# A change to a kernel

A Trainium2 kernel in raw Bass. Each change is traced through the code before it is run; then its result is given, and at the end why.

## The inputs

From the reference program:

~~~python
kernel_name = 'mk_xattn_ffn_d1_seqx_r8_160c64'
~~~

The reference program's inputs, by name, type and shape:

~~~text
x: float32 [4, 256, 256]
ctx_1024: float32 [4, 256, 128]
L0_xattn_Wq: float32 [128, 128]
L0_xattn_bq: float32 [128]
L0_xattn_Wk: float32 [128, 128]
L0_xattn_bk: float32 [128]
L0_ffn_gate_w: float32 [8, 256]
L0_ffn_w_gate: float32 [8, 128, 256]
L0_ffn_w_up: float32 [8, 128, 256]
L0_ffn_w_down: float32 [8, 256, 128]
L0_ffn_sh_gate: float32 [256, 256]
L0_ffn_sh_up: float32 [256, 256]
L0_ffn_sh_down: float32 [256, 256]
L0_ffn_se_gate_w: float32 [1, 256]
~~~

## The kernel

This version passes the check below. Lines that stand in the diff are not repeated here, as marked.

~~~python
from contextlib import ExitStack
import numpy as np
import concourse.bass as bass
from concourse import mybir
P = 128
B = 4
L = 256
D = 128
E = 8
LT = L // P
KT = L // P
HB = 2
HT = HB * LT
N = HB * L
UNITS = E + 2
# ... lines 16 to 22 stand in the diff
F32R = mybir.dt.float32r
I32 = mybir.dt.int32
U32 = mybir.dt.uint32
ALU = mybir.AluOpType
ACT = mybir.ActivationFunctionType
AX = mybir.AxisListType
def xattn_moe_kernel(nc, proj, x, router, ffn, out):
    with ExitStack() as ctx:
        def sb(name, shape, dt=F32):
            return ctx.enter_context(nc.sbuf_tensor(name, shape, dt))
        def sem(name):
            return ctx.enter_context(nc.semaphore(name))
        bank = [ctx.enter_context(nc.psum_tensor(f"bank{i}", [P, 512], F32)) for i in range(8)]
        gate_ps, up_ps, comb_ps = bank[0], bank[1], bank[2]
        acc_ps = bank[3:5]
        proj_sb = sb("proj_sb", [P, 2 + 2 * D + B * L])
# ... lines 39 to 52 stand in the diff
        mv = sb("mv", [P, B * LT, 2])
        veps = sb("veps", [P, B * LT])
        seed = sb("seed", [P, B * LT], I32)
        yy = sb("yy", [P, B * LT])
        rstd = sb("rstd", [P, B * LT])
        xc = sb("xc", [P, B * LT, L])
        xcT = sb("xcT", [P, B, KT, L])
        nmax = sb("nmax", [P, B * LT])
        psums = sb("psums", [P, B * LT])
        rsum = sb("rsum", [P, B * LT])
        pexp = sb("pexp", [P, B, LT, L])
        probT = sb("probT", [P, B, KT, L])
        x1 = sb("x1", [P, B * LT, L])
        stats2 = sb("stats2", [P, B * LT, 6])
        mv2 = sb("mv2", [P, B * LT, 2])
        rstd2 = sb("rstd2", [P, B * LT])
        xn = xc
        x1T = sb("x1T", [P, KT, B * L])
        xnT_hi = sb("xnT_hi", [P, KT, B * L], F32R)
        xnT_lo = sb("xnT_lo", [P, KT, B * L], F32R)
        score = sb("score", [P, HT, R])
        top = sb("top", [P, HT, 8])
        topi = sb("topi", [P, HT, 8], U32)
        margin = sb("margin", [P, HT, 2])
        tanh_sb = sb("tanh_sb", [P, HT, 2])
        unread, unread_in = sb("unread", [P, 1]), sb("unread_in", [P, 1])
        share = sb("share", [P, HT, 3])
        pick0 = sb("pick0", [P, HT, E])
# ... lines 81 to 99 stand in the diff
        xc_ready, xcT_ready, xcT_stored = sem("xc_ready"), sem("xcT_ready"), sem("xcT_stored")
        energy_ready, nmax_ready, exp_ready = sem("energy_ready"), sem("nmax_ready"), sem("exp_ready")
        prob_ready, probT_ready, probT_stored = sem("prob_ready"), sem("probT_ready"), sem("probT_stored")
        xm_ready, x1_ready, xn_ready = sem("xm_ready"), sem("x1_ready"), sem("xn_ready")
        xnT_ready, xnT_hi_ready, xnT_lo_ready = sem("xnT_ready"), sem("xnT_hi_ready"), sem("xnT_lo_ready")
# ... lines 105 to 110 stand in the diff
        act_hi_ready, act_lo_ready = sem("act_hi_ready"), sem("act_lo_ready")
        out_ready, out_stored = sem("out_ready"), sem("out_stored")
        dve_step = sem("dve_step")
        bq, bk = proj_sb[:, 0:1], proj_sb[:, 1:2]
# ... lines 115 to 128 stand in the diff
            return SCORE_BANK[h][:, 0:HT * 2 * R].rearrange("p (t r) -> p t r", t=HT)
        def w_of(w, g, kind, k):
            c = (kind * KT + k) * P
            return w[:, g % UNITS, c:c + P]
# ... lines 133 to 144 stand in the diff
            sp.wait_ge(out_stored, 16 * 2 * KT)
        @block.gpsimd
        def _(pool):
            def center(b):
                pool.wait_ge(mean_ready, b + 1)
                for i in range(b * LT, (b + 1) * LT):
                    last = pool.tensor_scalar(xc[:, i, :], x_sb[:, i, :], mv[:, i, 0:1], None, ALU.subtract)
                last.then_inc(xc_ready, 1)
            pool.memset(zeros[:], 0.0).then_inc(pool_step, 1)
            pool.wait_ge(pool_step, 1)
            pool.affine_select(out=ident[:], in_=zeros[:], compare_op=ALU.not_equal, fill=1.0, base=0,
                               pattern=[[-1, P]], channel_multiplier=1)
            pool.iota(iota8[:], pattern=[[0, HT], [1, E]], base=0, channel_multiplier=0,
# ... lines 158 to 188 stand in the diff
            def load_table(func):
                act.activation(unread[:], unread_in[:], func)
            def exps(b):
                act.wait_ge(nmax_ready, b + 1)
                for t in range(LT):
                    i = b * LT + t
                    last = act.activation(pexp[:, b, t, :], tiles(E_BANK[b])[:, t, :], ACT.Exp,
                                          bias=nmax[:, i:i + 1], accum_out=psums[:, i:i + 1])
                last.then_inc(exp_ready, 1)
            def store_probT(b):
                act.wait_ge(probT_ready, b + 1)
                act.copy(probT[:, b], tiles(PT_BANK[b])).then_inc(probT_stored, 1)
            def store_xnT_hi(b):
                act.wait_ge(xnT_ready, b + 1)
                act.copy(xnT_hi[:, :, b * L:(b + 1) * L], tiles(XNT_BANK[b])).then_inc(xnT_hi_ready, 1)
            def store_x1T(b):
                act.wait_ge(x1T_ready, b + 1)
                act.copy(x1T[:, :, b * L:(b + 1) * L], tiles(X1T_BANK[b])).then_inc(x1T_stored, 1)
            def routing_tanh(h):
                act.wait_ge(margin_ready, h + 1)
# ... lines 209 to 233 stand in the diff
                    act.wait_ge(weighted_ready, g - 1)
                act.activation(silu_sb[:, g % 2, :], gate_ps[:, :], ACT.Silu).then_inc(silu_ready, 1)
                if g == 0:
                    for step, i in between[0]:
                        step(i)
                act.wait_ge(act_ready, g + 1)
# ... lines 240 to 248 stand in the diff
            def then(ins):
                count[0] += 1
                ins.then_inc(dve_step, 1)
                dve.wait_ge(dve_step, count[0])
            def rsqrt(y, var, n0, n1):
                v, s, t = veps[:, n0:n1], seed[:, n0:n1], yy[:, n0:n1]
                then(dve.tensor_scalar(v, var, EPS, None, ALU.add))
                then(dve.tensor_scalar(s, v.bitcast(I32), 1, None, ALU.logical_shift_right))
                then(dve.tensor_scalar(y.bitcast(I32), s, -1.0, RSQRT_SEED, ALU.mult, ALU.add))
                for a, c in ((-RSQRT_A, RSQRT_A * RSQRT_B), (-0.5, 1.5)):
# ... lines 259 to 267 stand in the diff
                then(last)
                for i in range(b * LT, (b + 1) * LT):
                    last = dve.bn_aggr(m[:, i, :], st[:, i, :])
                return last
            def norm1_moments(b):
                dve.wait_ge(x_in[min(b, 2)], 16)
                moments(x_sb, stats, mv, b).then_inc(mean_ready, 1)
            def norm1_scale(h):
# ... lines 276 to 286 stand in the diff
                               negate=True).then_inc(nmax_ready, 1)
            def normalise(b):
                dve.wait_ge(exp_ready, b + 1)
                then(dve.reciprocal(rsum[:, b * LT:(b + 1) * LT], psums[:, b * LT:(b + 1) * LT]))
                for t in range(LT):
                    i = b * LT + t
                    last = dve.tensor_scalar(pexp[:, b, t, :], pexp[:, b, t, :], rsum[:, i:i + 1], None, ALU.mult)
                last.then_inc(prob_ready, 1)
            def add_attention(b):
                dve.wait_ge(xm_ready, b + 1)
                for t in range(LT):
                    i = b * LT + t
                    last = dve.scalar_tensor_tensor(x1[:, i, :], tiles(XM_BANK[b])[:, t, :], rstd[:, i:i + 1],
                                                    x_sb[:, i, :], ALU.mult, ALU.add)
                last.then_inc(x1_ready, 1)
            def norm2_moments(b):
                dve.wait_ge(x1_ready, b + 1)
                then(moments(x1, stats2, mv2, b))
            def norm2_scale(h):
                n0, n1 = h * HT, (h + 1) * HT
                rsqrt(rstd2[:, n0:n1], mv2[:, n0:n1, 1], n0, n1)
            def norm2(h):
                for i in range(h * HT, (h + 1) * HT):
                    last = dve.tensor_scalar(xn[:, i, :], x1[:, i, :], mv2[:, i, 0:1], rstd2[:, i:i + 1],
                                             ALU.subtract, ALU.mult)
                    if i % LT == LT - 1:
                        last.then_inc(xn_ready, 1)
            def store_xnT_lo(b):
                dve.wait_ge(xnT_hi_ready, b + 1)
                cols = slice(b * L, (b + 1) * L)
                dve.tensor_tensor(xnT_lo[:, :, cols], tiles(XNT_BANK[b]), xnT_hi[:, :, cols].bitcast(F32),
                                  ALU.subtract).then_inc(xnT_lo_ready, 1)
            def top_two(h):
                dve.wait_ge(score_ready, h + 1)
                then(dve.tensor_reduce(score[:], scores_of(h).rearrange("p t (i r) -> p t r i", i=2), AX.X, ALU.add))
                for t in range(HT):
                    dve.max(top[:, t, :], score[:, t, 0:E])
                then(dve.tensor_copy(margin[:, :, 1], score[:, :, E]))
                dve.tensor_tensor(margin[:, :, 0], top[:, :, 0], top[:, :, 1],
                                  ALU.subtract).then_inc(margin_ready, 1)
                for t in range(HT):
                    last = dve.max_index(topi[:, t, :], top[:, t, :], score[:, t, 0:E])
                then(last)
            def combine(h):
                for i, pick in enumerate((pick0, pick1)):
                    dve.tensor_tensor(pick[:], iota8[:], topi[:, :, i:i + 1].broadcast_to([P, HT, E]), ALU.is_equal)
                dve.wait_ge(tanh_ready, h + 1)
                dve.tensor_scalar(share[:, :, 0:2], tanh_sb[:], 0.5, 0.5, ALU.mult, ALU.add)
                then(dve.tensor_scalar(share[:, :, 2], tanh_sb[:, :, 0], -0.5, 0.5, ALU.mult, ALU.add))
                for i, pick in ((0, pick0), (2, pick1)):
                    last = dve.tensor_tensor(pick[:], pick[:], share[:, :, i:i + 1].broadcast_to([P, HT, E]), ALU.mult)
# ... lines 338 to 346 stand in the diff
                for k in range(KT):
                    rows = x1T[:, k, h * N:(h + 1) * N]
                    dve.tensor_tensor(rows, acc_ps[k][:, :], rows, ALU.add).then_inc(out_ready, 1)
# ... lines 350 to 368 stand in the diff
                store_xnT_lo(b)
            for b in range(HB, B):
                normalise(b)
# ... lines 372 to 386 stand in the diff
                dve.wait_ge(act_hi_ready, g + 1)
                dve.tensor_tensor(act_lo[:, g % 2, :], act_sb[:], act_hi[:, g % 2, :].bitcast(F32),
                                  ALU.subtract).then_inc(act_lo_ready, 1)
                for step, i in between.get(g, []):
                    step(i)
# ... lines 392 to 411 stand in the diff
                                     start=True, stop=True)
                last.then_inc(energy_ready, 1)
            def transpose_xc(b):
                pe.wait_ge(xc_ready, b + 1)
                transpose4(tiles(XCT_BANK[b]), xc[:, b * LT:(b + 1) * LT, :]).then_inc(xcT_ready, 1)
            def transpose_prob(b):
                pe.wait_ge(prob_ready, b + 1)
                transpose4(tiles(PT_BANK[b]), pexp[:, b]).then_inc(probT_ready, 1)
            def attend(b):
                pe.wait_ge(xcT_stored, b + 1)
                pe.wait_ge(probT_stored, b + 1)
                for t in range(LT):
                    for k in range(KT):
                        last = pe.matmul(tiles(XM_BANK[b])[:, t, :], xcT[:, b, k, t * P:(t + 1) * P],
                                         probT[:, b, k, :], start=(k == 0), stop=(k == KT - 1))
                last.then_inc(xm_ready, 1)
            def warm_up(n):
                for _ in range(n):
                    pe.matmul(comb_ps[:, :], warm[:, 0:P], warm[:], start=True, stop=True)
            def transpose_xn(b):
                pe.wait_ge(xn_ready, b + 1)
                transpose4(tiles(XNT_BANK[b]), xn[:, b * LT:(b + 1) * LT, :]).then_inc(xnT_ready, 1)
            def transpose_x1(b):
                transpose4(tiles(X1T_BANK[b]), x1[:, b * LT:(b + 1) * LT, :]).then_inc(x1T_ready, 1)
            def route(h):
                pe.wait_ge(router_split, 1)
                pe.wait_ge(xnT_lo_ready, (h + 1) * HB)
                for t in range(HT):
                    cols = slice(h * N + t * P, h * N + (t + 1) * P)
                    parts = [(a, k) for k in range(KT) for a in (xnT_lo, xnT_hi)]
                    for i, (a, k) in enumerate(parts):
                        last = pe.matmul(scores_of(h)[:, t, :], a[:, k, cols],
                                         router_parts[:, k].rearrange("p i r -> p (i r)"),
                                         start=(i == 0), stop=(i == len(parts) - 1))
                last.then_inc(score_ready, 1)
            def transpose_comb(h):
                pe.wait_ge(comb_ready, h + 1)
                for t in range(HT):
                    last = pe.transpose(COMBT_BANK[h][:, t * P:(t + 1) * P], comb_parts[:, t, :].bitcast(F32),
# ... lines 451 to 461 stand in the diff
                parts = [(w, a, k) for w, a in ((ffn_hi, xnT_hi), (ffn_lo, xnT_hi), (ffn_hi, xnT_lo))
                         for k in range(KT)]
                for i, (w, a, k) in enumerate(parts):
                    if i == 4:
                        pe.wait_ge(xnT_lo_ready, (g // UNITS + 1) * HB)
                    last = pe.matmul(ps[:, :], w_of(w, g, kind, k), a[:, k, cols],
                                     start=(i == 0), stop=(i == len(parts) - 1))
# ... lines 469 to 475 stand in the diff
                                     (((ffn_hi, act_lo),), act_lo_ready)):
                    pe.wait_ge(ready, g + 1)
                    for k in range(KT):
                        for w, a in parts:
                            last = pe.matmul(acc_ps[k][:, :], w_of(w, g, 2, k), a[:, g % 2, :],
                                             start=(g % UNITS == 0 and w is ffn_hi and a is act_hi),
                                             stop=(g % UNITS == UNITS - 1 and a is act_lo))
# ... lines 483 to 499 stand in the diff
            energy(3)
            warm_up(WARM)
            transpose_xn(0)
# ... lines 503 to 521 stand in the diff
                    pe.wait_ge(x1_ready, 4)
                elif (step, b) == (transpose_x1, 3):
# ... lines 524 to 550 stand in the diff
                    for b in range(HB):
                        transpose_x1(b)
                for step, i in between.get(g, []):
                    before_second(step, i)
                    step(i)
                if g >= 1:
                    down(g - 1)
            down(2 * UNITS - 1)
def kernel(x, ctx_1024, L0_xattn_Wq, L0_xattn_bq, L0_xattn_Wk, L0_xattn_bk, L0_ffn_gate_w, L0_ffn_w_gate,
           L0_ffn_w_up, L0_ffn_w_down, L0_ffn_sh_gate, L0_ffn_sh_up, L0_ffn_sh_down, L0_ffn_se_gate_w):
    import concourse.bacc as bacc
    from concourse.bass_utils import run_bass_kernel_spmd
    def rows(a):
        return np.asarray(a, dtype=np.float32)
    ctxT = rows(ctx_1024).reshape(B * L, D).T
    proj = np.concatenate([rows(L0_xattn_bq)[:, None], rows(L0_xattn_bk)[:, None], rows(L0_xattn_Wq).T,
                           rows(L0_xattn_Wk).T, ctxT], axis=1)
    router = np.concatenate([rows(L0_ffn_gate_w), rows(L0_ffn_se_gate_w), np.zeros((1, L), np.float32)], axis=0)
    router = router.T.reshape(KT, P, R).transpose(1, 0, 2)
    def hidden_blocks(experts, shared):
        w = np.concatenate([rows(experts), rows(shared).reshape(2, P, L)], axis=0)
        return w.reshape(UNITS, P, KT, P).transpose(0, 3, 2, 1).reshape(UNITS, P, KT * P)
    down = np.concatenate([rows(L0_ffn_w_down), rows(L0_ffn_sh_down).reshape(L, 2, P).transpose(1, 0, 2)], axis=0)
    ffn = np.concatenate([hidden_blocks(L0_ffn_w_gate, L0_ffn_sh_gate), hidden_blocks(L0_ffn_w_up, L0_ffn_sh_up),
                          down.transpose(0, 2, 1)], axis=2)
    nc = bacc.Bacc("TRN2", target_bir_lowering=False, num_devices=1)
    arrays = {"proj": proj, "x": rows(x).reshape(B * LT, P, L), "router": router, "ffn": ffn}
    arrays = {name: np.ascontiguousarray(a) for name, a in arrays.items()}
    args = [nc.dram_tensor(name, a.shape, F32, kind="ExternalInput").ap() for name, a in arrays.items()]
    out = nc.dram_tensor("out", (KT, P, B * L), F32, kind="ExternalOutput").ap()
    xattn_moe_kernel(nc, *args, out)
    result = run_bass_kernel_spmd(nc, [arrays], core_ids=[0]).results[0]["out"]
    return np.ascontiguousarray(result.reshape(L, B, L).transpose(1, 2, 0))
~~~

## The check

Each version is built for the chip and then run in the instruction-level simulator with its race detector on. The run must end, and the outputs must be finite and agree with the reference within bounds. A version can fail by a data race, a semaphore race, a deadlock, NaN or inf, wrong values, a read of memory that it has not written, or a refusal by the build. The simulator fills memory that was never written with NaN and refuses most reads of bytes that still belong to an earlier tile. The race detector takes semaphore waits and drains, with what follows from them, as order. Queue order serves between TensorE's matmuls and transposes, except in the row-tile case below; on another engine it does not order a compute instruction's write after an earlier compute instruction's read, whatever the distance. It also counts as data races, when nothing orders them, two engines on one PSUM bank and 32-partition quadrant, reads included; two matmuls from different row tiles of one tiling mode into one bank and quadrant; and two Pool instructions in which different Q7 cores both read or both write the same 16 partitions, the cores being counted from each operand's start partition. A wait on an engine's compute instruction covers its earlier compute instructions. Most reads of SBUF or PSUM bytes last written under another tensor's name are refused, padding included.

## Change 1, to the kernel above

~~~diff
--- before.py
+++ after.py
@@ -16,7 +16,11 @@
 R = E + 2
 WU = 3 * KT * P
 EPS = 1e-5
-WARM = 10
+WARM = 14
+SPLIT0 = 3
+DIRECT = 3
+SLOTS = 4
+ROWS = 32
 RSQRT_SEED = float(0x5F1FFFF9)
 RSQRT_A, RSQRT_B = 0.703952253, 2.38924456
 F32 = mybir.dt.float32
@@ -39,14 +43,14 @@
         x_sb = sb("x_sb", [P, B * LT, L])
         router_sb = sb("router_sb", [P, KT, R])
         router_parts = sb("router_parts", [P, KT, 2, R], F32R)
-        ffn_sb = sb("ffn_sb", [P, UNITS, WU])
+        ffn_sb = sb("ffn_sb", [P, SLOTS, WU])
         ffn_hi = sb("ffn_hi", [P, UNITS, WU], F32R)
         ffn_lo = sb("ffn_lo", [P, UNITS, WU], F32R)
         ident = sb("ident", [P, P])
         zeros = sb("zeros", [P, P])
         warm = sb("warm", [P, N], mybir.dt.bfloat16)
         iota8 = sb("iota8", [P, HT, E])
-        select = sb("select", [P, E + 1, P], F32R)
+        select = sb("select", [P, DIRECT, P], F32R)
         qT = sb("qT", [P, B * L])
         kT = sb("kT", [P, B * L])
         stats = sb("stats", [P, B * LT, 6])
@@ -81,19 +85,22 @@
         pick1 = sb("pick1", [P, HT, E])
         comb = sb("comb", [P, HT, E + 1])
         comb_parts = sb("comb_parts", [P, HT, P], F32R)
-        combT = sb("combT", [P, 2, N], F32R)
+        combT = sb("combT", [P, N], F32R)
+        comb_rows = sb("comb_rows", [P, 2, N])
+        comb_all = sb("comb_all", [P, E + 1, N])
         silu_sb = sb("silu_sb", [P, 2, N])
         weighted = sb("weighted", [P, N])
         act_sb = sb("act_sb", [P, N])
         act_hi = sb("act_hi", [P, 2, N], F32R)
         act_lo = sb("act_lo", [P, 2, N], F32R)
-        proj_in = [sem("proj_in0"), sem("proj_in1")]
+        proj_in = [sem("proj_in0"), sem("proj_in1"), sem("proj_in23")]
         x_in = [sem("x_in0"), sem("x_in1"), sem("x_in23")]
         router_in = sem("router_in")
         ffn_in = [sem(f"ffn_in{u}") for u in range(UNITS)]
         const_ready = sem("const_ready")
         pool_step = sem("pool_step")
         router_split = sem("router_split")
+        ffn_hi_ready = sem("ffn_hi_ready")
         ffn_split = sem("ffn_split")
         warm_ready, mean_ready = sem("warm_ready"), sem("mean_ready")
         qk_ready, q_stored, k_stored = sem("qk_ready"), sem("q_stored"), sem("k_stored")
@@ -105,6 +112,8 @@
         x1T_ready, x1T_stored = sem("x1T_ready"), sem("x1T_stored")
         score_ready, margin_ready, tanh_ready = sem("score_ready"), sem("margin_ready"), sem("tanh_ready")
         comb_ready, combT_ready, combT_stored = sem("comb_ready"), sem("combT_ready"), sem("combT_stored")
+        rows_stored = sem("rows_stored")
+        comb_in = [sem(f"comb_in{e}") for e in range(E + 1)]
         cb_ready, gate_ready, up_ready, down_ready = (sem("cb_ready"), sem("gate_ready"), sem("up_ready"),
                                                       sem("down_ready"))
         silu_ready, weighted_ready, act_ready = sem("silu_ready"), sem("weighted_ready"), sem("act_ready")
@@ -115,14 +124,17 @@
         wqT, wkT = proj_sb[:, 2:2 + D], proj_sb[:, 2 + D:2 + 2 * D]
         C0 = 2 + 2 * D
         ctxT = proj_sb[:, C0:C0 + B * L]
+        Q_BANK = [bank[3], bank[0], bank[3]]
+        K_BANK = [bank[4], bank[2], bank[4]]
         E_BANK = [bank[6], bank[1], bank[3], bank[4]]
-        XCT_BANK = [bank[5], bank[0], bank[6], bank[7]]
-        PT_BANK = [bank[7], bank[2], bank[7], bank[5]]
+        XCT_BANK = [bank[5], bank[0], bank[7], bank[3]]
+        PT_BANK = [bank[7], bank[2], bank[4], bank[5]]
         XM_BANK = [bank[5], bank[0], bank[5], bank[6]]
         XNT_BANK = [bank[6], bank[1], bank[7], bank[5]]
         X1T_BANK = [bank[7], bank[2], bank[6], bank[7]]
         SCORE_BANK = [bank[5], bank[5]]
         COMBT_BANK = [bank[6], bank[6]]
+        CTX = [(0, L), (L, N), (N, B * L)]
         def tiles(ps):
             return ps[:, :].rearrange("p (t n) -> p t n", t=2)
         def scores_of(h):
@@ -133,12 +145,20 @@
         block = ctx.enter_context(nc.Block())
         @block.sync
         def _(sp):
-            sp.dma_start(proj_sb[:, 0:C0 + N], proj[:, 0:C0 + N]).then_inc(proj_in[0], 16)
-            sp.dma_start(proj_sb[:, C0 + N:], proj[:, C0 + N:]).then_inc(proj_in[1], 16)
+            for i, (c0, c1) in enumerate(((0, C0 + L), (C0 + L, C0 + N), (C0 + N, C0 + B * L))):
+                sp.dma_start(proj_sb[:, c0:c1], proj[:, c0:c1]).then_inc(proj_in[i], 16)
             sp.dma_start(router_sb[:], router).then_inc(router_in, 16)
             for u in range(UNITS):
-                sp.dma_start(ffn_sb[:, u, :], ffn[u]).then_inc(ffn_in[u], 16)
+                if u >= SLOTS:
+                    sp.wait_ge(ffn_split, u - SLOTS + 1)
+                sp.dma_start(ffn_sb[:, u % SLOTS, :], ffn[u]).then_inc(ffn_in[u], 16)
             for h in range(2):
+                sp.wait_ge(rows_stored, h + 1)
+                for e in range(0 if h else DIRECT, E + 1):
+                    if h:
+                        sp.wait_ge(weighted_ready, e + 1 if e < E else UNITS)
+                    sp.dma_start(comb_all[:, e, :], comb_rows[ROWS + e:ROWS + e + 1, h:h + 1, :]
+                                 .broadcast_to([1, P, N])).then_inc(comb_in[e], 16)
                 for k in range(KT):
                     sp.wait_ge(out_ready, h * KT + k + 1)
                     sp.dma_start(out[k, :, h * N:(h + 1) * N], x1T[:, k, h * N:(h + 1) * N]).then_inc(out_stored, 16)
@@ -158,31 +178,40 @@
                       allow_small_or_imprecise_dtypes=True).then_inc(const_ready, 1)
             for b in range(HB):
                 center(b)
+            pool.wait_ge(router_in, 16)
+            pool.tensor_copy(router_parts[:, :, 0], router_sb[:]).then_inc(pool_step, 1)
+            pool.wait_ge(pool_step, 2)
+            pool.tensor_tensor(router_parts[:, :, 1], router_sb[:], router_parts[:, :, 0].bitcast(F32),
+                               ALU.subtract).then_inc(router_split, 1)
             pool.memset(select[:].bitcast(F32), 0.0)
             pool.memset(comb_parts[:].bitcast(F32), 0.0).then_inc(pool_step, 1)
-            pool.wait_ge(pool_step, 2)
+            pool.wait_ge(pool_step, 3)
             for base in (0, -(E + 1)):
                 pool.affine_select(out=select[:], in_=select[:], compare_op=ALU.not_equal, fill=1.0, base=base,
-                                   pattern=[[-1, E + 1], [0, P]], channel_multiplier=1).then_inc(pool_step, 1)
-                pool.wait_ge(pool_step, 3 if base == 0 else 4)
-            pool.wait_ge(router_in, 16)
-            pool.tensor_copy(router_parts[:, :, 0], router_sb[:]).then_inc(pool_step, 1)
-            pool.wait_ge(pool_step, 5)
-            pool.tensor_tensor(router_parts[:, :, 1], router_sb[:], router_parts[:, :, 0].bitcast(F32),
-                               ALU.subtract).then_inc(router_split, 1)
+                                   pattern=[[-1, DIRECT], [0, P]], channel_multiplier=1).then_inc(pool_step, 1)
+                pool.wait_ge(pool_step, 4 if base == 0 else 5)
             for u in range(UNITS):
-                pool.wait_ge(ffn_in[u], 16)
-                pool.tensor_copy(ffn_hi[:, u, :], ffn_sb[:, u, :]).then_inc(pool_step, 1)
-                pool.wait_ge(pool_step, u + 6)
-                pool.tensor_tensor(ffn_lo[:, u, :], ffn_sb[:, u, :], ffn_hi[:, u, :].bitcast(F32),
+                pool.wait_ge(ffn_hi_ready, u + 1)
+                pool.tensor_tensor(ffn_lo[:, u, :], ffn_sb[:, u % SLOTS, :], ffn_hi[:, u, :].bitcast(F32),
                                    ALU.subtract).then_inc(ffn_split, 1)
+                if u in (0, 1):
+                    center(HB + u)
         @block.scalar
         def _(act):
             for b, (t0, t1) in enumerate(((0, LT), (LT, HT), (HT, B * LT))):
                 act.dma_start(x_sb[:, t0:t1, :], x[t0:t1].rearrange("t p n -> p t n")).then_inc(x_in[b], 16)
-            def store_q(h):
-                act.wait_ge(qk_ready, 2 * h + 1)
-                act.activation(qT[:, h * N:(h + 1) * N], acc_ps[0][:, :], ACT.Identity, bias=bq).then_inc(q_stored, 1)
+            def store(dst, bias, i, ps, stored, which):
+                cols = slice(*CTX[i])
+                act.wait_ge(qk_ready, 2 * i + which + 1)
+                act.activation(dst[:, cols], ps[:, 0:CTX[i][1] - CTX[i][0]], ACT.Identity,
+                               bias=bias).then_inc(stored, 1)
+            def store_q(i):
+                store(qT, bq, i, Q_BANK[i], q_stored, 0)
+            def store_k(i):
+                store(kT, bk, i, K_BANK[i], k_stored, 1)
+            def split_hi(u):
+                act.wait_ge(ffn_in[u], 16)
+                act.copy(ffn_hi[:, u, :], ffn_sb[:, u % SLOTS, :]).then_inc(ffn_hi_ready, 1)
             def store_xcT(b):
                 act.wait_ge(xcT_ready, b + 1)
                 act.copy(xcT[:, b], tiles(XCT_BANK[b])).then_inc(xcT_stored, 1)
@@ -209,25 +238,34 @@
                 act.activation(tanh_sb[:], margin[:], ACT.Tanh, scale=0.5).then_inc(tanh_ready, 1)
             def store_combT(h):
                 act.wait_ge(combT_ready, h + 1)
-                act.copy(combT[:, h], COMBT_BANK[h][:, :]).then_inc(combT_stored, 1)
+                act.copy(combT[:], COMBT_BANK[h][:, :]).then_inc(combT_stored, 1)
+            def store_rows(h):
+                act.wait_ge(combT_ready, h + 1)
+                rows = slice(ROWS, ROWS + E + 1)
+                act.copy(comb_rows[rows, h, :], COMBT_BANK[h][rows, :]).then_inc(rows_stored, 1)
             act.wait_ge(warm_ready, 1)
             load_table(ACT.Exp)
-            store_q(0)
+            for i in range(HB):
+                store_q(i)
+                store_k(i)
+            store_xcT(0)
             exps(0)
             exps(1)
-            store_q(1)
-            for b in range(HB):
-                store_probT(b)
-                store_xcT(b)
+            store_q(2)
+            store_probT(0)
+            store_xcT(1)
+            store_probT(1)
+            for u in range(SPLIT0):
+                split_hi(u)
             for b in range(HB):
                 store_xnT_hi(b)
             for b in range(HB, B):
                 exps(b)
             load_table(ACT.Silu)
-            between = {0: [(routing_tanh, 0), (store_x1T, 0), (store_x1T, 1), (store_combT, 0)],
-                       1: [(store_probT, 2), (store_probT, 3)], 2: [(store_xcT, 2), (store_xcT, 3)],
-                       7: [(store_xnT_hi, 2), (store_xnT_hi, 3), (store_x1T, 2)],
-                       8: [(store_x1T, 3), (routing_tanh, 1)], 9: [(store_combT, 1)]}
+            between = {0: [(routing_tanh, 0), (store_x1T, 0), (store_x1T, 1), (store_probT, 2), (store_combT, 0),
+                           (store_probT, 3), (store_xcT, 2), (store_xcT, 3)],
+                       6: [(store_xnT_hi, 2), (store_xnT_hi, 3), (store_x1T, 2)],
+                       7: [(store_x1T, 3), (routing_tanh, 1)], 8: [(store_rows, 1)]}
             for g in range(2 * UNITS):
                 act.wait_ge(gate_ready, g + 1)
                 if g >= 2:
@@ -240,9 +278,13 @@
                 if g >= 2:
                     act.wait_ge(down_ready, g - 1)
                 act.copy(act_hi[:, g % 2, :], act_sb[:]).then_inc(act_hi_ready, 1)
-                if g:
+                if g == 0:
+                    store_rows(0)
+                else:
                     for step, i in between.get(g, []):
                         step(i)
+                if SPLIT0 + g < UNITS:
+                    split_hi(SPLIT0 + g)
         @block.vector
         def _(dve):
             count = [0]
@@ -259,9 +301,9 @@
                     then(dve.scalar_tensor_tensor(t, y, a, y, ALU.mult, ALU.mult))
                     then(dve.tensor_tensor(t, t, v, ALU.mult))
                     then(dve.scalar_tensor_tensor(y, t, c, y, ALU.add, ALU.mult))
-            def store_k(h):
-                dve.wait_ge(qk_ready, 2 * h + 2)
-                dve.tensor_scalar(kT[:, h * N:(h + 1) * N], acc_ps[1][:, :], bk, None, ALU.add).then_inc(k_stored, 1)
+            def store_k(i):
+                dve.wait_ge(qk_ready, 2 * i + 2)
+                dve.tensor_scalar(kT[:, slice(*CTX[i])], K_BANK[i][:, :], bk, None, ALU.add).then_inc(k_stored, 1)
             def moments(src, st, m, b):
                 for i in range(b * LT, (b + 1) * LT):
                     last = dve.bn_stats(st[:, i, :], src[:, i, :])
@@ -276,11 +318,6 @@
                 n0, n1 = h * HT, (h + 1) * HT
                 dve.wait_ge(mean_ready, (h + 1) * HB)
                 rsqrt(rstd[:, n0:n1], mv[:, n0:n1, 1], n0, n1)
-            def center(b):
-                dve.wait_ge(mean_ready, b + 1)
-                for i in range(b * LT, (b + 1) * LT):
-                    last = dve.tensor_scalar(xc[:, i, :], x_sb[:, i, :], mv[:, i, 0:1], None, ALU.subtract)
-                last.then_inc(xc_ready, 1)
             def row_max(b):
                 dve.wait_ge(energy_ready, b + 1)
                 dve.reduce_max(nmax[:, b * LT:(b + 1) * LT], tiles(E_BANK[b]), AX.X,
@@ -338,9 +375,12 @@
                 then(last)
                 dve.tensor_copy(comb[:, :, E], share[:, :, 1])
                 then(dve.tensor_tensor(comb[:, :, 0:E], pick0[:], pick1[:], ALU.add))
-                then(dve.tensor_copy(comb_parts[:, :, 0:E + 1], comb[:]))
-                dve.tensor_tensor(comb_parts[:, :, E + 1:2 * (E + 1)], comb[:],
-                                  comb_parts[:, :, 0:E + 1].bitcast(F32), ALU.subtract).then_inc(comb_ready, 1)
+                plain = dve.tensor_copy(comb_parts[:, :, ROWS:ROWS + E + 1].bitcast(F32), comb[:])
+                if h == 0:
+                    then(dve.tensor_copy(comb_parts[:, :, 0:E + 1], comb[:]))
+                    plain = dve.tensor_tensor(comb_parts[:, :, E + 1:2 * (E + 1)], comb[:],
+                                              comb_parts[:, :, 0:E + 1].bitcast(F32), ALU.subtract)
+                plain.then_inc(comb_ready, 1)
             def finish(h):
                 dve.wait_ge(down_ready, (h + 1) * UNITS)
                 dve.wait_ge(x1T_stored, (h + 1) * HB)
@@ -350,19 +390,20 @@
             dve.memset(unread_in[:], 0.0)
             dve.memset(warm[:], 0.0).then_inc(warm_ready, 1)
             norm1_moments(0)
-            store_k(0)
             norm1_moments(1)
+            norm1_scale(0)
             row_max(0)
             row_max(1)
             normalise(0)
             normalise(1)
-            store_k(1)
-            norm1_scale(0)
+            store_k(2)
+            norm1_moments(2)
             for b in range(HB):
                 add_attention(b)
                 norm2_moments(b)
             norm2_scale(0)
             norm2(0)
+            norm1_moments(3)
             for b in range(HB, B):
                 row_max(b)
             for b in range(HB):
@@ -372,15 +413,20 @@
             dve.wait_ge(const_ready, 1)
             top_two(0)
             combine(0)
-            between = {0: [(norm1_moments, 2), (norm1_moments, 3)], 1: [(center, 2), (center, 3)],
-                       2: [(norm1_scale, 1)], 3: [(add_attention, 2), (add_attention, 3)],
-                       4: [(norm2_moments, 2), (norm2_moments, 3)], 5: [(norm2_scale, 1)], 6: [(norm2, 1)],
-                       7: [(store_xnT_lo, 2), (store_xnT_lo, 3)],
-                       8: [(top_two, 1), (combine, 1)], UNITS: [(finish, 0)]}
+            between = {1: [(norm1_scale, 1)], 2: [(add_attention, 2), (add_attention, 3)],
+                       3: [(norm2_moments, 2), (norm2_moments, 3)], 4: [(norm2_scale, 1)], 5: [(norm2, 1)],
+                       6: [(store_xnT_lo, 2), (store_xnT_lo, 3)],
+                       7: [(top_two, 1), (combine, 1)], UNITS: [(finish, 0)]}
             for g in range(2 * UNITS):
                 dve.wait_ge(silu_ready, g + 1)
-                dve.wait_ge(cb_ready, g + 1)
-                dve.tensor_tensor(weighted[:], comb_ps[:, :], silu_sb[:, g % 2, :], ALU.mult).then_inc(weighted_ready, 1)
+                if g < DIRECT:
+                    dve.wait_ge(cb_ready, g + 1)
+                    weights = comb_ps[:, :]
+                else:
+                    e = min(g % UNITS, E)
+                    dve.wait_ge(comb_in[e], 16 * (1 + (g >= UNITS and e >= DIRECT)))
+                    weights = comb_all[:, e, :]
+                dve.tensor_tensor(weighted[:], weights, silu_sb[:, g % 2, :], ALU.mult).then_inc(weighted_ready, 1)
                 dve.wait_ge(weighted_ready, g + 1)
                 dve.wait_ge(up_ready, g + 1)
                 dve.tensor_tensor(act_sb[:], up_ps[:, :], weighted[:], ALU.mult).then_inc(act_ready, 1)
@@ -392,20 +438,21 @@
             finish(1)
         @block.tensor
         def _(pe):
-            def project(h):
-                for i, w in enumerate((wqT, wkT)):
-                    if h:
-                        pe.wait_ge((q_stored, k_stored)[i], 1)
-                    pe.matmul(acc_ps[i][:, :], w, ctxT[:, h * N:(h + 1) * N], start=True,
-                              stop=True).then_inc(qk_ready, 1)
+            def project(i):
+                c0, c1 = CTX[i]
+                pe.wait_ge(proj_in[i], 16)
+                for w, ps, stored in ((wqT, Q_BANK[i], q_stored), (wkT, K_BANK[i], k_stored)):
+                    if i == HB:
+                        pe.wait_ge(stored, 1)
+                    pe.matmul(ps[:, 0:c1 - c0], w, ctxT[:, c0:c1], start=True, stop=True).then_inc(qk_ready, 1)
             def transpose4(dst, src):
                 for k in range(KT):
                     for t in range(LT):
                         last = pe.transpose(dst[:, k, t * P:(t + 1) * P], src[:, t, k * P:(k + 1) * P], ident[:])
                 return last
             def energy(b):
-                pe.wait_ge(q_stored, b // HB + 1)
-                pe.wait_ge(k_stored, b // HB + 1)
+                pe.wait_ge(q_stored, min(b, HB) + 1)
+                pe.wait_ge(k_stored, min(b, HB) + 1)
                 for t in range(LT):
                     n = b * L + t * P
                     last = pe.matmul(tiles(E_BANK[b])[:, t, :], qT[:, n:n + P], kT[:, b * L:(b + 1) * L],
@@ -451,11 +498,10 @@
                                         ident[:])
                 last.then_inc(combT_ready, 1)
             def weights_of_tokens(g):
-                pe.wait_ge(combT_stored, g // UNITS + 1)
+                pe.wait_ge(combT_stored, 1)
                 if g >= 1:
                     pe.wait_ge(weighted_ready, g)
-                pe.matmul(comb_ps[:, :], select[:, min(g % UNITS, E), :], combT[:, g // UNITS], start=True,
-                          stop=True).then_inc(cb_ready, 1)
+                pe.matmul(comb_ps[:, :], select[:, g, :], combT[:], start=True, stop=True).then_inc(cb_ready, 1)
             def hidden(g, kind, ps):
                 cols = slice(g // UNITS * N, (g // UNITS + 1) * N)
                 pe.wait_ge(xnT_hi_ready, (g // UNITS + 1) * HB)
@@ -469,7 +515,8 @@
                 return last
             def down(g):
                 if g == 0:
-                    pe.wait_ge(exp_ready, B)
+                    pe.wait_ge(probT_stored, 3)
+                    pe.wait_ge(xcT_stored, 4)
                 if g == UNITS:
                     pe.wait_ge(out_ready, KT)
                 for parts, ready in ((((ffn_hi, act_hi), (ffn_lo, act_hi)), act_hi_ready),
@@ -483,17 +530,16 @@
                 last.then_inc(down_ready, 1)
             pe.wait_ge(warm_ready, 1)
             warm_up(8)
-            pe.wait_ge(proj_in[0], 16)
             project(0)
+            project(1)
+            pe.wait_ge(const_ready, 1)
+            transpose_xc(0)
             energy(0)
             energy(1)
-            pe.wait_ge(proj_in[1], 16)
-            project(1)
-            pe.wait_ge(const_ready, 1)
+            project(2)
+            transpose_xc(1)
             transpose_prob(0)
-            transpose_xc(0)
             transpose_prob(1)
-            transpose_xc(1)
             attend(0)
             attend(1)
             energy(2)
@@ -503,19 +549,19 @@
             transpose_xn(1)
             def before_second(step, b):
                 if (step, b) == (transpose_prob, 2):
-                    pe.wait_ge(x1T_stored, 1)
+                    pe.wait_ge(exp_ready, 4)
                 elif (step, b) == (transpose_prob, 3):
                     pe.wait_ge(margin_ready, 1)
                 elif (step, b) == (transpose_xc, 2):
-                    pe.wait_ge(combT_stored, 1)
+                    pe.wait_ge(x1T_stored, 1)
                 elif (step, b) == (transpose_xc, 3):
-                    pe.wait_ge(probT_stored, 3)
+                    pe.wait_ge(exp_ready, 3)
                 elif (step, b) == (attend, 2):
                     pe.wait_ge(probT_stored, 4)
                 elif (step, b) == (attend, 3):
+                    pe.wait_ge(rows_stored, 1)
+                elif (step, b) == (transpose_xn, 2):
                     pe.wait_ge(xcT_stored, 3)
-                elif (step, b) == (transpose_xn, 2):
-                    pe.wait_ge(xcT_stored, 4)
                 elif (step, b) == (transpose_xn, 3):
                     pe.wait_ge(x1_ready, 3)
                 elif (step, b) == (transpose_x1, 2):
@@ -524,27 +570,31 @@
                     pe.wait_ge(xnT_lo_ready, 3)
                 elif (step, b) == (transpose_comb, 1):
                     pe.wait_ge(x1T_stored, 3)
-            between = {
-                       2: [(transpose_xc, 2), (transpose_xc, 3)], 3: [(attend, 2), (attend, 3)],
-                       7: [(transpose_xn, 2), (transpose_xn, 3), (transpose_x1, 2)],
-                       8: [(transpose_x1, 3), (route, 1)], 9: [(transpose_comb, 1)]}
+            between = {1: [(attend, 2), (attend, 3)],
+                       6: [(transpose_xn, 2), (transpose_xn, 3), (transpose_x1, 2)],
+                       7: [(transpose_x1, 3), (route, 1)], 8: [(transpose_comb, 1)]}
             for g in range(2 * UNITS):
                 if g < UNITS:
                     pe.wait_ge(ffn_split, g + 1)
                 if g >= 1:
                     pe.wait_ge(silu_ready, g)
+                if g == 1:
+                    before_second(transpose_prob, 2)
+                    transpose_prob(2)
+                    transpose_comb(0)
+                    before_second(transpose_prob, 3)
+                    transpose_prob(3)
+                    for b in (2, 3):
+                        before_second(transpose_xc, b)
+                        transpose_xc(b)
+                    pe.wait_ge(x1T_stored, 2)
+                    weights_of_tokens(0)
                 hidden(g, 0, gate_ps).then_inc(gate_ready, 1)
                 if g == 0:
                     route(0)
-                elif g == 1:
-                    transpose_comb(0)
-                    pe.wait_ge(x1T_stored, 2)
-                    weights_of_tokens(0)
-                    for b in (2, 3):
-                        before_second(transpose_prob, b)
-                        transpose_prob(b)
+                elif g < DIRECT:
+                    weights_of_tokens(g)
                 if g >= 1:
-                    weights_of_tokens(g)
                     pe.wait_ge(act_ready, g)
                 hidden(g, 1, up_ps).then_inc(up_ready, 1)
                 if g == 0:
~~~

### Trace

1. Hunks in order.
   - Constants: WARM 14, SPLIT0 3, DIRECT 3, SLOTS 4, ROWS 32.
   - Buffers: `ffn_sb` cut to 4 slots, `select` to 3 units, `combT` to one half; `comb_rows` and `comb_all` are new.
   - Semaphores: a third `proj_in`; `ffn_hi_ready`, `rows_stored` and nine `comb_in` are new.
   - Banks: `Q_BANK`/`K_BANK` and `CTX` added; XCT for b=2,3 goes to banks 7 and 3, PT for b=2 to bank 4.
   - SP: three proj loads, ring waits on `ffn_split`, row broadcasts into `comb_all` ahead of the output stores.
   - Pool: router split moved earlier, `center(2)`/`center(3)` taken over, the hi split lost.
   - ACT: takes the k stores for i=0,1, the hi split, `store_rows`.
   - DVE: reordered prologue, plain columns in `comb_parts`, weights read from `comb_all` for g>=3.
   - PE: three projections, second-half attention moved to g=1, new bank waits.

2. Space. `ffn_sb` goes from 30720 to 12288 bytes per partition, `select` from 4608 to 1536, `combT` from 4096 to 2048; `comb_rows` adds 4096 and `comb_all` 18432. The net is 1024 bytes less, so space does not grow.

3. Is `k_stored`, now incremented by ACT and DVE, a semaphore race? ACT increments for i=0,1. DVE `store_k(2)` waits `qk_ready` 6, given by `project(2)`, which PE issues after `energy(1)` waited `k_stored` 2. The DVE increment is always third.

4. First-half banks. `transpose_xc(1)` writes bank 0, read before by `store_q(1)`; `energy(1)` waited `q_stored` 2. `transpose_prob(1)` writes bank 2, read by ACT `store_k(1)`; the same `energy(1)` waited `k_stored` 2. `energy(2)` and `energy(3)` reuse banks 3 and 4 after both counts reach 3.

5. Pool moved `router_split` ahead of `pool.memset(comb_parts...)`. Can DVE `combine(0)` write `comb_parts` before the memset? `route(0)` stands after `hidden(0, 0, gate_ps)`, and PE first does `pe.wait_ge(ffn_split, g + 1)`. Pool increments `ffn_split` only after `pool_step` 5, past the memset. `score_ready` therefore carries the order. The counts on `pool_step` run 1, 2 (router copy), 3 (memset), 4, 5, matching the waits.

6. The ffn ring. DMA u=4 into slot 0 waits `ffn_split` 1; Pool's lo(0) came after `ffn_hi_ready` 1, so both readers are done. u=9 waits `ffn_split` 6, which needs `split_hi(5)` at the end of ACT's g=2. PE at g=3 needs unit 3, split at the end of ACT's g=0. Progress holds through the last, u=9, split at the end of ACT's g=6.

7. The PE block at g==1. `transpose_prob(2)` into bank 4 waits `exp_ready` 4, the reader of `E_BANK[3]`. `transpose_prob(3)` into bank 5 waits `margin_ready` 1, after the scores were read. `transpose_xc(2)` into bank 7 waits `x1T_stored` 1; `transpose_xc(3)` into bank 3 waits `exp_ready` 3. ACT drains in the order probT2, combT0, probT3, xcT2, xcT3, which PE's order prob2, comb, prob3, xc2, xc3 feeds. `attend(3)` into bank 6 waits `rows_stored` 1, after both ACT readers of the COMBT bank. `down(0)` waits `probT_stored` 3 and `xcT_stored` 4 before writing banks 4 and 3.

8. Routing rows. Plain weights sit in columns 32 to 40, so transposed rows 32 to 40; `store_rows` starts at partition 32 on both sides. `select` is nonzero only in rows 0 to 2 and 9 to 11, so the plain rows add nothing to the direct matmul.

9. SP's output section, first pass. At h=0 it waits `rows_stored` 1, sends e=3..8 (each `comb_in[e]` becomes 16), then runs `for k in range(KT)` with `sp.wait_ge(out_ready, h * KT + k + 1)`, waiting for 1 and then 2. Only after these does h become 1. DVE at g=3 waits `comb_in[3]` at 16: SP reaches it after `ffn_split` 6, which depends only on g<=2. g=4..9 use e=4..8 in the same way, so the first half completes.

10. What does DVE need at g=10? `e = min(10 % 10, 8) = 0`. The wait is `16 * (1 + (True and 0 >= 3))`, that is 16 on `comb_in[0]`. At h=0 the SP loop starts at e=DIRECT=3, so `comb_in[0]` is still 0. Its only increment is the e=0 DMA of h=1.

11. Can SP reach that DMA? It stands at `sp.wait_ge(out_ready, 1)` of h=0. `out_ready` is incremented only in `finish`. `finish(0)` is listed as `UNITS: [(finish, 0)]`, and the DVE loop runs `between.get(g, [])` at the end of trip g=10, after the `comb_in` wait, the multiplies and the `act_lo` step. The other call, `finish(1)`, follows the whole loop. DVE thus waits for a DMA that SP will issue only after DVE has passed that wait.

12. Does another queue break the cycle? `comb_in` is incremented only by SP, `out_ready` only by DVE. `rows_stored` 2 comes from ACT at g=8, so it is met, but SP does not get far enough to test it. PE stalls too: after its g=10 gate it needs only `act_ready` 10 for the up product, and it can finish `down(9)`, then waits at g=11 for act_ready 11. The Trainium skill describes each engine as having its own instruction stream, synchronised through semaphores; nothing lets SP skip a wait. The relevant SP and DVE lines are all printed.

13. Remaining: h=1's overwrite of `comb_all[:, e]` waits `weighted_ready` e+1, or 10 for e=8, which would protect earlier reads. The broadcast DMA takes a `[1, P, N]` source against a `[P, N]` destination; element counts agree and the source repeats, which a DMA may do. Whether the builder accepts the differing ranks is not settled by the printed lines.

14. Weighing: no earlier race was found in the traced waits. The cycle in steps 9 to 11 does not depend on timing: SP holds h=1's row DMAs behind h=0's output, while DVE needs row 0 of h=1 before producing that output. The forecast is a hang at g=10.

Verdict before the run: it deadlocks (chance of passing: 3 in 100).

### Result

The version deadlocked.

~~~text
DeadlockException: Deadlock detected!
simulate(): machine quiescent with 6 timeline(s) still parked — deadlock:
  Core 0: DVE waits for SP, SP waits for DVE.
  Core 0: DVE is stuck at I-700 (TensorTensor, kernel.py:429): comb_in0 (Sem151) is 0 and must be >= 16. SP I-85 (DMACopy, kernel.py:160) would add 16, but comes 3 instructions after I-80, where SP is stuck.
  Core 0: SP is stuck at I-80 (DMACopy, kernel.py:164): out_ready (Sem169) is 0 and must be >= 1. DVE I-708 (TensorTensor, kernel.py:389) would add 1, but comes 5 instructions after I-700, where DVE is stuck; 3 more instructions would add to it.
  Core 0: ACT is stuck at I-314 (EventSemaphore, just before kernel.py:280): act_ready (Sem166) is 10 and must be >= 11. DVE I-703 (TensorTensor, kernel.py:432) would add 1, but comes 2 instructions after I-700, where DVE is stuck; 9 more instructions would add to it.
  Core 0: PL is stuck at I-1550 (EventSemaphore, just after kernel.py:195): barrier_Pool_Activation_PE_DVE_SP_gather (Sem96) is 0 and must be >= 4. ACT I-1541 (Drain, just after kernel.py:280) would add 1, but comes 39 instructions after I-314, where ACT is stuck; 3 more instructions would add to it.
  Core 0: PE is stuck at I-1303 (EventSemaphore, just before kernel.py:513): act_ready (Sem166) is 10 and must be >= 11. DVE I-703 (TensorTensor, kernel.py:432) would add 1, but comes 2 instructions after I-700, where DVE is stuck; 9 more instructions would add to it.
~~~

## Trying a fix

Steps 9 to 11 found this cycle. DVE I-700 is the g=10 product wanting `comb_in0` at 16; SP I-85 supplies it but stands behind I-80, `out_ready` 1, whose producer I-708 is in `finish(0)`. The second half's rows must be sent before any output wait.

~~~diff
--- before.py
+++ after.py
@@ -160,4 +160,5 @@
                     sp.dma_start(comb_all[:, e, :], comb_rows[ROWS + e:ROWS + e + 1, h:h + 1, :]
                                  .broadcast_to([1, P, N])).then_inc(comb_in[e], 16)
+            for h in range(2):
                 for k in range(KT):
                     sp.wait_ge(out_ready, h * KT + k + 1)
~~~

SP now sends both halves' rows first. The h=1 waits need `rows_stored` 2, from ACT at g=8, and `weighted_ready` up to 10, from g=9, so neither needs `finish(0)`. Those waits still guard `comb_all` and both increments of each `comb_in`. Only then come the output waits, on which no engine depends beyond SP. The counts of `out_stored` and the buffer space stay unchanged. The remaining risk is a fault past g=10 that the hang hid. Chance of passing: 86 in 100.

The patched version passed the check.

The run confirms that the cycle is gone and the outputs agree with the reference; the patched version was not run on a chip. The patch cures the fault and keeps the broadcasts. It puts h=0's stores behind h=1's broadcasts. "Must be sent before any output wait" is too wide: h=0's output waits need only the e=0 row ahead of them. "Both increments of each `comb_in`" holds only for e=3 to 8: `comb_in` 0 to 2 get one increment each, from the rows of h=1. By the code, `finish(0)` could instead run before g=10's `comb_in` wait.

## Why change 1 failed

An engine's stream does not pass an unmet wait, so a load queued behind a wait for a result cannot feed the work that makes this result. That SP and DVE each run their own stream, ordered only by semaphores, comes from the Trainium skill's architecture page.

Before the change, PE made the weights of both halves from `combT`, and SP's output waits stood last in its stream with no load behind them. A chip would hang as well: the skill's page on debugging hangs lists unsatisfiable semaphore waits as a cause.

The trace in hindsight. Steps 9 to 11 decided it, and they hold. Step 12's account of PE also matches the message.

The recounts hold: 1024 bytes less in step 2, `qk_ready` 6 in step 3, `ffn_split` 6 in step 6.

The doubt in step 13, whether the builder takes the `[1, P, N]` source, is settled: the failing version was already built and simulated, and the patched version passes with that DMA. The trace named no second fault, and the patched version's run showed none behind the first.

To carry over. When a queue gains new loads next to waits for results, check for each consumer that the load it needs is not issued behind a wait that cannot be met without that consumer's later work, directly or through other queues, especially at the first trip of the second half, where some loads have no first-half copy.
